# A change to a kernel

A Trainium2 kernel in Tile for eight cores. Each change is traced through the code before it is run; then its result is given, and at the end why.

## The inputs

From the reference program:

~~~python
kernel_name = 'mk_decoder_postln_d1_seqx_r8_f6d164'
~~~

The reference program's inputs, by name, type and shape, before any split over the cores:

~~~text
x: bfloat16 [64, 64, 128]
ctx_1024: bfloat16 [64, 64, 128]
L0_attn_Wqkv: bfloat16 [128, 384]
L0_attn_Wout: bfloat16 [128, 128]
L0_xattn_Wq: bfloat16 [128, 1024]
L0_xattn_bq: bfloat16 [1024]
L0_xattn_Wk: bfloat16 [128, 1024]
L0_xattn_bk: bfloat16 [1024]
L0_xattn_Wv: bfloat16 [128, 1024]
L0_xattn_bv: bfloat16 [1024]
L0_xattn_Wu: bfloat16 [1024, 128]
L0_xattn_bu: bfloat16 [128]
L0_ffn_Wg: bfloat16 [128, 8]
L0_ffn_Ws1: bfloat16 [128, 256]
L0_ffn_Ws3: bfloat16 [128, 256]
L0_ffn_Ws2: bfloat16 [256, 128]
L0_ffn_We1: bfloat16 [8, 128, 256]
L0_ffn_We3: bfloat16 [8, 128, 256]
L0_ffn_We2: bfloat16 [8, 256, 128]
~~~

## The kernel

This version passes the check below.

~~~python
import math
import numpy as np
import ml_dtypes
from concourse import mybir
ACT = mybir.ActivationFunctionType
ALU = mybir.AluOpType
F32 = mybir.dt.float32
BF16 = mybir.dt.bfloat16
F16 = mybir.dt.float16
U32 = mybir.dt.uint32
_MESH = ("core_a", "core_b", "hbm")
_R8 = math.sqrt(8.0)
def input_shard_spec():
    return {"x": (_MESH, None, None), "ctx_1024": (_MESH, None, None)}
def _tables():
    bf = ml_dtypes.bfloat16
    slopes = np.array([2.0 ** (-0.5 * (h + 1)) for h in range(16)], dtype=np.float32)
    k = np.arange(64)[:, None]
    q = np.arange(64)[None, :]
    ab = np.zeros((2, 64, 8, 64), dtype=np.float32)
    for h in range(16):
        ab[h % 2, :, h // 2, :] = np.where(k <= q, _R8 * slopes[h] * (k - q), -65504.0)
    ab = ab.reshape(128, 512).astype(np.float16)
    head = np.arange(128) // 8
    t = np.zeros((128, 142), dtype=np.float32)
    t[:, 0:128] = np.eye(128)
    for p in range(128):
        t[p, 128 + head[p] % 4] = 1.0
        t[p, 132 + (head[p] // 4) % 2] = 1.0
    t[:, 134:142] = np.arange(8)
    return t.astype(bf), ab
def kernel(tc, ins, outs):
    nc = tc.nc
    out = outs[0][:, :, :]
    ins = {k: v[(slice(None),) * len(v.shape)] for k, v in ins.items()}
    x, ctx = ins["x"], ins["ctx_1024"]
    t_id, t_ab = _tables()
    d_id = nc.inline_tensor(t_id, name="tab_id")
    d_ab = nc.inline_tensor(t_ab, name="tab_ab")
    with (
        tc.sbuf_pool(name="const", bufs=1) as cp,
        tc.sbuf_pool(name="act", bufs=1) as ap_,
        tc.sbuf_pool(name="wk", bufs=4) as wk,
        tc.sbuf_pool(name="coll", bufs=1) as xp,
        tc.psum_pool(name="ps", bufs=8) as ps,
    ):
        def bank(shape, name, dt=F32):
            return ps.tile(shape, dt, name=name, tag="s")
        xt = cp.tile([128, 4, 128], BF16, name="xt")
        ct = cp.tile([128, 4, 128], BF16, name="ct")
        cid = cp.tile([128, 142], BF16, name="cid")
        abias = cp.tile([128, 2, 2, 2, 64], F16, name="abias")
        wqkv = cp.tile([128, 384], BF16, name="wqkv")
        wout = cp.tile([128, 128], BF16, name="wout")
        xwq = cp.tile([128, 1024], BF16, name="xwq")
        xwk = cp.tile([128, 1024], BF16, name="xwk")
        xwv = cp.tile([128, 1024], BF16, name="xwv")
        wu = cp.tile([128, 4, 2, 128], BF16, name="wu")
        brow = cp.tile([9, 128], BF16, name="brow")
        bvrow = cp.tile([16, 64], BF16, name="bvrow")
        wg = cp.tile([128, 8], BF16, name="wg")
        w1 = cp.tile([128, 9, 256], BF16, name="w1")
        w3 = cp.tile([128, 9, 256], BF16, name="w3")
        w2 = cp.tile([128, 9, 2, 128], BF16, name="w2")
        ld = nc.sync
        ld.dma_start(out=xt[:], in_=x.flatten_outer_dims().rearrange("(n p) d -> p n d", p=128))
        nc.scalar.dma_start(out=cid[:], in_=d_id[:, :])
        ld.dma_start(out=wqkv[:], in_=ins["L0_attn_Wqkv"][:, :])
        nc.scalar.dma_start(out=abias[:].rearrange("p a b c q -> p (a b c q)"), in_=d_ab[:, :])
        ld.dma_start(out=ct[:], in_=ctx.flatten_outer_dims().rearrange("(n p) d -> p n d", p=128))
        ld.dma_start(out=xwk[:], in_=ins["L0_xattn_Wk"][:, :])
        ld.dma_start(out=xwv[:], in_=ins["L0_xattn_Wv"][:, :])
        ld.dma_start(out=wout[:], in_=ins["L0_attn_Wout"][:, :])
        ld.dma_start(out=brow[0:8, :], in_=ins["L0_xattn_bq"].rearrange("(r p) -> r p", p=128))
        ld.dma_start(out=brow[8:9, :], in_=ins["L0_xattn_bu"].unsqueeze(0))
        ld.dma_start(out=xwq[:], in_=ins["L0_xattn_Wq"][:, :])
        ld.dma_start(out=wg[:], in_=ins["L0_ffn_Wg"][:, :])
        ld.dma_start(out=bvrow[:], in_=ins["L0_xattn_bv"].rearrange("(r p) -> r p", p=64))
        wu5 = ins["L0_xattn_Wu"].rearrange("(j pp h2 dv) m -> pp dv j h2 m", j=4, pp=2, h2=2)
        for pp in range(2):
            for h2 in range(2):
                ld.dma_start(out=wu[pp * 64 : pp * 64 + 64, :, h2, :], in_=wu5[pp, :, :, h2, :])
        ld.dma_start(out=w1[:, 0, :], in_=ins["L0_ffn_Ws1"][:, :])
        ld.dma_start(out=w3[:, 0, :], in_=ins["L0_ffn_Ws3"][:, :])
        ld.dma_start(out=w2[:, 0], in_=ins["L0_ffn_Ws2"].rearrange("(c f) d -> f c d", f=128))
        ld.dma_start(out=w1[:, 1:9, :], in_=ins["L0_ffn_We1"].rearrange("e d f -> d e f"))
        ld.dma_start(out=w3[:, 1:9, :], in_=ins["L0_ffn_We3"].rearrange("e d f -> d e f"))
        ld.dma_start(out=w2[:, 1:9], in_=ins["L0_ffn_We2"].rearrange("e (c f) d -> f e c d", f=128))
        ident = cid[:, 0:128]
        vblk = cp.tile([128, 8, 8, 18], F16, name="vblk")
        nc.vector.memset(vblk[:], 0.0)
        mhalf = cp.tile([128, 1], F32, name="mhalf")
        nc.gpsimd.memset(mhalf[:], -0.5)
        ones1 = cp.tile([1, 128], F16, name="ones1")
        nc.gpsimd.memset(ones1[:], 1.0)
        onesq = cp.tile([128, 128], BF16, name="onesq")
        nc.gpsimd.memset(onesq[:], 1.0)
        nc.gpsimd.memset(vblk[0:64, :, :, 8:9], 1.0)
        nc.gpsimd.memset(vblk[64:128, :, :, 17:18], 1.0)
        xv = cp.tile([128, 4, 16, 65], F16, name="xv")
        nc.gpsimd.memset(xv[:, :, :, 64:65], 1.0)
        cst = cp.tile([128, 14], F32, name="cst")
        nc.vector.tensor_copy(cst[:], cid[:, 128:142])
        idx = cp.tile([128, 136], F16, name="idx")
        nc.gpsimd.tensor_copy(idx[:, 0:128], ident)
        idh = idx[:, 0:128]
        def transpose4(src, name, dt, idn, cpy):
            dst = ap_.tile([128, 512], dt, name=name)
            pt = bank([128, 512], "pt", dt)
            for n in range(4):
                nc.tensor.transpose(pt[:, n * 128 : n * 128 + 128], src[:, n, :], idn)
            cpy(dst[:], pt[:])
            return dst
        xT = transpose4(xt, "xT", BF16, ident, nc.vector.tensor_copy)
        pk = bank([128, 512], "pk")
        nc.tensor.matmul(pk[:], lhsT=wqkv[:, 128:256], rhs=xT[:], start=True, stop=True)
        pq = bank([128, 512], "pq")
        nc.tensor.matmul(pq[:], lhsT=wqkv[:, 0:128], rhs=xT[:], start=True, stop=True)
        ks = ap_.tile([128, 8, 64], F16, name="ks")
        nc.vector.tensor_copy(ks[:].rearrange("p b k -> p (b k)"), pk[:])
        kexp = ap_.tile([128, 8, 4, 64], F16, name="kexp")
        qexp = ap_.tile([128, 2, 512], F16, name="qexp")
        for j in range(2):
            nc.scalar.activation(qexp[:, j, :], pq[:], ACT.Copy, scale=cst[:, 4 + j : 5 + j])
        for j in range(4):
            nc.vector.tensor_scalar(kexp[:, :, j, :], ks[:], cst[:, j : j + 1], None, ALU.mult)
        xdup = ap_.tile([128, 8, 2, 64], BF16, name="xdup")
        for u in range(2):
            nc.gpsimd.tensor_copy(xdup[:, :, u, :], xT[:].rearrange("p (b k) -> p b k", b=8))
        cT = transpose4(ct, "cT", BF16, ident, nc.vector.tensor_copy)
        for hb in range(2):
            pv = bank([128, 4, 128], "pv")
            for b in range(4):
                nc.tensor.matmul(
                    pv[:, b, :],
                    lhsT=xdup[:, 4 * hb + b].rearrange("p u k -> p (u k)"),
                    rhs=wqkv[:, 256:384],
                    start=True,
                    stop=True,
                )
            for h2 in range(2):
                sl = slice(h2 * 64, h2 * 64 + 64)
                cpy = nc.vector.tensor_copy if h2 else nc.scalar.copy
                cpy(
                    vblk[sl, 4 * hb : 4 * hb + 4, :, h2 * 9 : h2 * 9 + 8],
                    pv[sl].rearrange("p b (r u d) -> p b r u d", r=8, u=2)[:, :, :, h2, :],
                )
        def ln_stats(r):
            st = wk.tile([128, 6], F32, name="st")
            nc.vector.bn_stats(st[:], r)
            mv = wk.tile([128, 2], F32, name="mv")
            nc.vector.bn_aggr(mv[:], st[:])
            ve = wk.tile([128, 1], F32, name="ve")
            nc.gpsimd.tensor_scalar(ve[:], mv[:, 1:2], 1e-5, None, ALU.add)
            rs = wk.tile([128, 1], F32, name="rs")
            nc.gpsimd.tensor_tensor(rs[:], ve[:], mhalf[:], ALU.pow)
            return mv, rs
        def ln_apply(dst, r, mv, rs):
            nc.vector.tensor_scalar(dst, r, mv[:, 0:1], rs[:], ALU.subtract, ALU.mult)
        x1T = ap_.tile([128, 512], F16, name="x1T")
        def self_attn(n):
            pT = wk.tile([128, 2, 2, 4, 64], F16, name="pT")
            for G in range(2):
                rows = slice(64 * G, 64 * G + 64)
                sc = bank([128, 2, 4, 64], "sc")
                for u in range(2):
                    b = 2 * n + u
                    for j in range(2):
                        for hh in range(2):
                            nc.tensor.matmul(
                                sc[:, u, 2 * j + hh, :],
                                lhsT=kexp[rows, b, 2 * hh : 2 * hh + 2, :].rearrange("p a k -> p (a k)"),
                                rhs=qexp[rows, j, b * 64 : b * 64 + 64],
                                start=u == 0 and j == 0 and hh == 0,
                                stop=False,
                                skip_group_check=True,
                            )
                nc.tensor.matmul(
                    sc[:].rearrange("p u r q -> p u (r q)"),
                    lhsT=idh,
                    rhs=abias[:, G].rearrange("p j h q -> p (j h q)").unsqueeze(1).to_broadcast([128, 2, 256]),
                    start=False,
                    stop=True,
                    skip_group_check=True,
                )
                nc.scalar.activation(pT[:, G], sc[:], ACT.Exp, scale=1.0 / _R8)
            po = bank([128, 16, 9], "po")
            for u in range(2):
                for p in range(8):
                    nc.tensor.matmul(
                        po[u * 64 : u * 64 + 64, 2 * p : 2 * p + 2, :].rearrange("q h d -> q (h d)"),
                        lhsT=pT[:, p // 4, u, p % 4, :],
                        rhs=vblk[:, 2 * n + u, p, :],
                        start=True,
                        stop=True,
                    )
            rc = wk.tile([128, 16, 1], F32, name="rc")
            nc.vector.reciprocal(rc[:], po[:, :, 8:9])
            on = wk.tile([128, 16, 8], F16, name="on")
            nc.vector.tensor_tensor(on[:], po[:, :, 0:8], rc[:].to_broadcast([128, 16, 8]), ALU.mult)
            poT = bank([128, 128], "poT", F16)
            nc.tensor.transpose(poT[:], on[:].rearrange("p h d -> p (h d)"), idh)
            oT = wk.tile([128, 128], F16, name="oT")
            nc.vector.tensor_copy(oT[:], poT[:])
            pr = bank([128, 128], "pr")
            nc.tensor.matmul(pr[:], lhsT=xT[:, n * 128 : n * 128 + 128], rhs=ident, start=True, stop=False)
            nc.tensor.matmul(pr[:], lhsT=oT[:], rhs=wout[:], start=False, stop=True)
            mv, rs = ln_stats(pr[:])
            x1 = wk.tile([128, 128], F16, name="x1")
            ln_apply(x1[:], pr[:], mv, rs)
            pt = bank([128, 128], "pt1", F16)
            nc.tensor.transpose(pt[:], x1[:], idh)
            nc.vector.tensor_copy(x1T[:, n * 128 : n * 128 + 128], pt[:])
        kT = ap_.tile([128, 8, 512], F16, name="kT")
        def kproj(p):
            pk2 = bank([128, 512], "pk2")
            nc.tensor.matmul(pk2[:], lhsT=xwk[:, p * 128 : p * 128 + 128], rhs=cT[:], start=True, stop=True)
            (nc.vector.tensor_copy if p % 4 == 3 else nc.scalar.copy)(kT[:, p, :], pk2[:])
        def vproj(n):
            for c in range(2):
                pv2 = bank([128, 512], "pv2")
                nc.tensor.matmul(
                    pv2[:], lhsT=cT[:, n * 128 : n * 128 + 128], rhs=xwv[:, c * 512 : c * 512 + 512], start=True, stop=True
                )
                (nc.vector.tensor_copy if c else nc.scalar.copy)(
                    xv[:, n, 8 * c : 8 * c + 8, 0:64], pv2[:].rearrange("p (h d) -> p h d", h=8)
                )
        bcol = cp.tile([128, 9], F32, name="bcol")
        wux = cp.tile([128, 8, 136], F16, name="wux")
        crow = cp.tile([1, 136], F16, name="crow")
        sgb = cp.tile([128, 8], F32, name="sgb")
        def consts():
            pb = bank([128, 9], "pb", BF16)
            nc.tensor.transpose(pb[:], brow[:], ident[0:9, 0:9])
            nc.vector.tensor_copy(bcol[:], pb[:])
        def consts2():
            buT = cp.tile([128, 1], F16, name="buT")
            nc.vector.tensor_copy(buT[:], bcol[:, 8:9])
            nc.gpsimd.tensor_copy(idx[:, 128:136], wg[:])
            psg = bank([128, 8], "psg")
            nc.tensor.matmul(psg[:], lhsT=onesq[:], rhs=wg[:], start=True, stop=True)
            nc.vector.tensor_copy(sgb[:], psg[:])
            bvT = cp.tile([128, 8], F16, name="bvT")
            for pp in range(2):
                pb2 = bank([128, 16], "pb2", BF16)
                nc.tensor.transpose(pb2[pp * 64 : pp * 64 + 64, :], bvrow[:], ident[0:16, 0:16])
                sl = slice(pp * 64, pp * 64 + 64)
                nc.vector.tensor_copy(
                    bvT[sl, :].rearrange("p (j h) -> p j h", j=4),
                    pb2[sl].rearrange("p (j a h) -> p j a h", j=4, a=2)[:, :, pp, :],
                )
            wuT = ap_.tile([128, 8, 128], BF16, name="wuT")
            wu8 = wu[:].rearrange("p j h m -> p (j h) m")
            for c in range(2):
                pw = bank([128, 4, 128], "pwT", BF16)
                for i in range(4):
                    nc.tensor.transpose(pw[:, i, :], wu8[:, 4 * c + i, :], ident)
                nc.vector.tensor_copy(wuT[:, 4 * c : 4 * c + 4, :], pw[:])
            nc.gpsimd.tensor_copy(wux[:, :, 0:128], wu8)
            pwg = bank([128, 8, 8], "pwg")
            for i in range(8):
                nc.tensor.matmul(pwg[:, i, :], lhsT=wuT[:, i, :], rhs=wg[:], start=True, stop=True)
            nc.vector.tensor_copy(wux[:, :, 128:136], pwg[:])
            pc = bank([1, 136], "pc")
            for i in range(8):
                nc.tensor.matmul(pc[:], lhsT=bvT[:, i : i + 1], rhs=wux[:, i, :], start=i == 0, stop=False)
            nc.tensor.matmul(pc[:], lhsT=buT[:], rhs=idx[:], start=False, stop=True)
            nc.vector.tensor_copy(crow[:], pc[:])
        qT = ap_.tile([128, 8, 512], F16, name="qT")
        def qproj(hf):
            ht = slice(hf * 256, hf * 256 + 256)
            for pp in range(4):
                pq2 = bank([128, 2, 256], "pq2")
                for k in range(2):
                    p = 2 * pp + k
                    nc.tensor.matmul(
                        pq2[:, k, :], lhsT=xwq[:, p * 128 : p * 128 + 128], rhs=x1T[:, ht], start=True, stop=True
                    )
                if pp == 3:
                    nc.vector.tensor_tensor(
                        qT[:, 2 * pp : 2 * pp + 2, ht],
                        pq2[:],
                        bcol[:, 2 * pp : 2 * pp + 2].unsqueeze(2).to_broadcast([128, 2, 256]),
                        ALU.add,
                    )
                else:
                    for k in range(2):
                        p = 2 * pp + k
                        nc.scalar.activation(qT[:, p, ht], pq2[:, k, :], ACT.Identity, bias=bcol[:, p : p + 1])
        x2 = ap_.tile([128, 4, 128], F16, name="x2")
        x2T = ap_.tile([128, 512], F16, name="x2T")
        ges = [wk.tile([128, 2, 8], F32, name=f"ge{h}") for h in range(2)]
        gate_exps = []
        def x_attn(n):
            pT = wk.tile([128, 2, 8, 64], F16, name="pT2")
            scs = [bank([128, 8, 64], "sc2") for _ in range(2)]
            for p in range(8):
                for u in range(2):
                    for h2 in range(2):
                        hs = slice(h2 * 64, h2 * 64 + 64)
                        ts = slice((2 * n + u) * 64, (2 * n + u) * 64 + 64)
                        nc.tensor.matmul(
                            scs[h2][u * 64 : u * 64 + 64, p, :], lhsT=kT[hs, p, ts], rhs=qT[hs, p, ts], start=True, stop=True
                        )
            for h2 in range(2):
                nc.scalar.activation(pT[:, h2], scs[h2][:], ACT.Exp, scale=0.125)
            oT = wk.tile([128, 4, 2, 2, 64], F16, name="oT2")
            for u in range(2):
                us = slice(u * 64, u * 64 + 64)
                on = wk.tile([128, 8, 64], F16, name="on2")
                for c in range(2):
                    po = bank([128, 4, 65], "po2")
                    for pi in range(4):
                        p = 4 * c + pi
                        for h2 in range(2):
                            nc.tensor.matmul(
                                po[h2 * 64 : h2 * 64 + 64, pi, :],
                                lhsT=pT[us, h2, p, :],
                                rhs=xv[us, n, 2 * p + h2, :],
                                start=True,
                                stop=True,
                            )
                    rc = wk.tile([128, 4, 1], F32, name="rc2")
                    nc.vector.reciprocal(rc[:], po[:, :, 64:65])
                    nc.vector.tensor_tensor(
                        on[:, 4 * c : 4 * c + 4, :], po[:, :, 0:64], rc[:].to_broadcast([128, 4, 64]), ALU.mult
                    )
                pt = bank([128, 512], "pt2", F16)
                for j in range(4):
                    nc.tensor.transpose(
                        pt[:, j * 128 : j * 128 + 128], on[:, 2 * j : 2 * j + 2, :].rearrange("p a d -> p (a d)"), idh
                    )
                nc.scalar.copy(oT[:, :, :, u, :], pt[:].rearrange("p (j h q) -> p j h q", j=4, h=2))
            pr = bank([128, 136], "pr2")
            nc.tensor.matmul(pr[:], lhsT=x1T[:, n * 128 : n * 128 + 128], rhs=idx[:], start=True, stop=False)
            nc.tensor.matmul(pr[:], lhsT=ones1[:], rhs=crow[:], start=False, stop=False)
            for i in range(8):
                nc.tensor.matmul(
                    pr[:],
                    lhsT=oT[:, i // 2, i % 2].rearrange("p u q -> p (u q)"),
                    rhs=wux[:, i, :],
                    start=False,
                    stop=i == 7,
                )
            mv, rs = ln_stats(pr[:, 0:128])
            t8 = wk.tile([128, 8], F32, name="t8")
            nc.vector.scalar_tensor_tensor(t8[:], sgb[:], mv[:, 0:1], pr[:, 128:136], ALU.mult, ALU.subtract)
            ge = ges[n // 2]
            gate_exps.append(nc.scalar.activation(ge[:, n % 2, :], t8[:], ACT.Exp, scale=rs[:]))
            ln_apply(x2[:, n, :], pr[:, 0:128], mv, rs)
            pt = bank([128, 128], "pt3", F16)
            nc.tensor.transpose(pt[:], x2[:, n, :], idh)
            nc.vector.tensor_copy(x2T[:, n * 128 : n * 128 + 128], pt[:])
        iota = cst[:, 6:14]
        wts = []
        def gates(hf):
            ge = ges[hf]
            g1 = wk.tile([128, 2, 8], F32, name="g1")
            nc.vector.tensor_scalar(g1[:], ge[:], 1.0, None, ALU.add)
            gt = wk.tile([128, 2, 8], F32, name="gt")
            nc.vector.reciprocal(gt[:], g1[:])
            m8 = wk.tile([128, 2, 8], F32, name="m8")
            i8 = wk.tile([128, 2, 8], U32, name="i8")
            for t in range(2):
                nc.vector.max(m8[:, t, :], gt[:, t, :])
                nc.vector.max_index(i8[:, t, :], m8[:, t, :], gt[:, t, :])
            sm = wk.tile([128, 2, 1], F32, name="sm")
            nc.vector.tensor_tensor(sm[:], m8[:, :, 0:1], m8[:, :, 1:2], ALU.add)
            rm = wk.tile([128, 2, 1], F32, name="rm")
            nc.vector.reciprocal(rm[:], sm[:])
            vn = wk.tile([128, 2, 2], F32, name="vn")
            nc.vector.scalar_tensor_tensor(
                vn[:], m8[:, :, 0:2], 1.0 / 3.0, rm[:].to_broadcast([128, 2, 2]), ALU.mult, ALU.mult
            )
            eq = wk.tile([128, 2, 2, 8], F32, name="eq")
            nc.vector.tensor_tensor(
                eq[:],
                iota.unsqueeze(1).unsqueeze(1).to_broadcast([128, 2, 2, 8]),
                i8[:, :, 0:2].unsqueeze(3).to_broadcast([128, 2, 2, 8]),
                ALU.is_equal,
            )
            nc.vector.tensor_tensor(eq[:], eq[:], vn[:].unsqueeze(3).to_broadcast([128, 2, 2, 8]), ALU.mult)
            wt = wk.tile([128, 2, 8], F16, name="wt")
            nc.vector.tensor_tensor(wt[:], eq[:, :, 0, :], eq[:, :, 1, :], ALU.add)
            wts.append(wt)
        xs = ap_.tile([128, 2, 8, 256], F16, name="xs")
        def weigh(hf):
            ht = slice(hf * 256, hf * 256 + 256)
            for e2 in range(4):
                pw = bank([128, 2, 256], "pw")
                for k in range(2):
                    for t in range(2):
                        nc.tensor.matmul(
                            pw[:, k, t * 128 : t * 128 + 128],
                            lhsT=wts[hf][:, t, 2 * e2 + k : 2 * e2 + k + 1].to_broadcast([128, 128]),
                            rhs=idh,
                            start=True,
                            stop=True,
                        )
                wb = wk.tile([128, 2, 256], F16, name="wb")
                nc.scalar.copy(wb[:], pw[:])
                nc.vector.tensor_tensor(
                    xs[:, hf, 2 * e2 : 2 * e2 + 2, :], wb[:], x2T[:, ht].unsqueeze(1).to_broadcast([128, 2, 256]), ALU.mult
                )
        mine = xp.tile([128, 2, 256], BF16, name="mine")
        every = xp.tile([128, 2, 8, 256], BF16, name="every")
        def ffn(hf):
            ht = slice(hf * 256, hf * 256 + 256)
            py = bank([128, 2, 128], "py")
            for t in range(2):
                nc.tensor.matmul(
                    py[:, t, :],
                    lhsT=x2T[:, hf * 256 + t * 128 : hf * 256 + t * 128 + 128],
                    rhs=idh,
                    start=t == 0,
                    stop=False,
                    skip_group_check=True,
                )
            for e in range(9):
                pa = bank([128, 512], "pa")
                for c in range(2):
                    nc.tensor.matmul(
                        pa[:, c * 256 : c * 256 + 256],
                        lhsT=w1[:, e, c * 128 : c * 128 + 128],
                        rhs=x2T[:, ht],
                        start=True,
                        stop=True,
                    )
                pb = bank([128, 512], "pbb")
                rb = x2T[:, ht] if e == 0 else xs[:, hf, e - 1, :]
                for c in range(2):
                    nc.tensor.matmul(
                        pb[:, c * 256 : c * 256 + 256], lhsT=w3[:, e, c * 128 : c * 128 + 128], rhs=rb, start=True, stop=True
                    )
                sl = wk.tile([128, 512], BF16, name="sl")
                ins_ = nc.scalar.activation(sl[:], pa[:], ACT.Silu)
                silus.append(ins_)
                hh = wk.tile([128, 2, 256], BF16, name="hh")
                hv = hh[:].rearrange("p c t -> p (c t)")
                if e == 0:
                    nc.vector.scalar_tensor_tensor(hv, pb[:], 1.0 / 3.0, sl[:], ALU.mult, ALU.mult)
                else:
                    nc.vector.tensor_tensor(hv, pb[:], sl[:], ALU.mult)
                for c in range(2):
                    for t in range(2):
                        nc.tensor.matmul(
                            py[:, t, :],
                            lhsT=hh[:, c, t * 128 : t * 128 + 128],
                            rhs=w2[:, e, c, :],
                            start=False,
                            stop=e == 8 and c == 1,
                            skip_group_check=True,
                        )
            for t in range(2):
                mv, rs = ln_stats(py[:, t, :])
                ln_apply(mine[:, hf, t * 128 : t * 128 + 128], py[:, t, :], mv, rs)
        silus = []
        for p in range(2):
            kproj(p)
        self_attn(0)
        consts()
        self_attn(1)
        for p in range(2, 8):
            kproj(p)
        vproj(0)
        vproj(1)
        self_attn(2)
        self_attn(3)
        qproj(0)
        consts2()
        x_attn(0)
        x_attn(1)
        vproj(2)
        vproj(3)
        qproj(1)
        x_attn(2)
        x_attn(3)
        gates(0)
        gates(1)
        weigh(0)
        weigh(1)
        of = out.flatten_outer_dims().rearrange("(r f n p) d -> f p r n d", p=128, f=2, n=2)
        with tc.collective(replica_groups=[list(range(8))], shared_outs=[every[:]], sems=2) as cc:
            for hf in range(2):
                ffn(hf)
                inc = cc.remote_dma_broadcast_einops(
                    every[:, hf], mine[:, hf], remote_sem=cc.sems[hf], repeat="R p f -> S p R f"
                )
                cc.wait_inc(cc.sems[hf], inc, acquire=[every[:, hf]])
                for n, eng in enumerate((nc.sync, nc.scalar)):
                    eng.dma_start(out=of[hf, :, :, n, :], in_=every[:, hf, :, n * 128 : n * 128 + 128])
        for g in gate_exps:
            pass
~~~

## The check

Each version is built for the chip and then run in the instruction-level simulator with its race detector on. The run must end, and the outputs must be finite and agree with the reference within bounds. A version can fail by a data race, a semaphore race, a deadlock, NaN or inf, wrong values, a read of memory that it has not written, or a refusal by the build. The simulator fills memory that was never written with NaN and refuses most reads of bytes that still belong to an earlier tile. Tile gives a tile its slot at its first write; tiles of one tag take their slots in the order in which the code first writes them, while other ready work may be reordered; a deadlock over slots is found when the kernel is built.

## Change 1, to the kernel above

~~~diff
--- before.py
+++ after.py
@@ -158,7 +158,10 @@
         def ln_apply(dst, r, mv, rs):
             nc.vector.tensor_scalar(dst, r, mv[:, 0:1], rs[:], ALU.subtract, ALU.mult)
         x1T = ap_.tile([128, 512], F16, name="x1T")
+        done = set()
         def self_attn(n):
+            for _ in range(n):
+                yield
             pT = wk.tile([128, 2, 2, 4, 64], F16, name="pT")
             for G in range(2):
                 rows = slice(64 * G, 64 * G + 64)
@@ -184,6 +187,7 @@
                     skip_group_check=True,
                 )
                 nc.scalar.activation(pT[:, G], sc[:], ACT.Exp, scale=1.0 / _R8)
+            yield
             po = bank([128, 16, 9], "po")
             for u in range(2):
                 for p in range(8):
@@ -198,19 +202,24 @@
             nc.vector.reciprocal(rc[:], po[:, :, 8:9])
             on = wk.tile([128, 16, 8], F16, name="on")
             nc.vector.tensor_tensor(on[:], po[:, :, 0:8], rc[:].to_broadcast([128, 16, 8]), ALU.mult)
+            yield
             poT = bank([128, 128], "poT", F16)
             nc.tensor.transpose(poT[:], on[:].rearrange("p h d -> p (h d)"), idh)
             oT = wk.tile([128, 128], F16, name="oT")
             nc.vector.tensor_copy(oT[:], poT[:])
+            yield
             pr = bank([128, 128], "pr")
             nc.tensor.matmul(pr[:], lhsT=xT[:, n * 128 : n * 128 + 128], rhs=ident, start=True, stop=False)
             nc.tensor.matmul(pr[:], lhsT=oT[:], rhs=wout[:], start=False, stop=True)
             mv, rs = ln_stats(pr[:])
+            yield
             x1 = wk.tile([128, 128], F16, name="x1")
             ln_apply(x1[:], pr[:], mv, rs)
+            yield
             pt = bank([128, 128], "pt1", F16)
             nc.tensor.transpose(pt[:], x1[:], idh)
             nc.vector.tensor_copy(x1T[:, n * 128 : n * 128 + 128], pt[:])
+            done.add(("self", n))
         kT = ap_.tile([128, 8, 512], F16, name="kT")
         def kproj(p):
             pk2 = bank([128, 512], "pk2")
@@ -256,18 +265,24 @@
                 for i in range(4):
                     nc.tensor.transpose(pw[:, i, :], wu8[:, 4 * c + i, :], ident)
                 nc.vector.tensor_copy(wuT[:, 4 * c : 4 * c + 4, :], pw[:])
-            nc.gpsimd.tensor_copy(wux[:, :, 0:128], wu8)
+            nc.vector.tensor_copy(wux[:, :, 0:128], wu8)
+            yield
+            yield
             pwg = bank([128, 8, 8], "pwg")
             for i in range(8):
                 nc.tensor.matmul(pwg[:, i, :], lhsT=wuT[:, i, :], rhs=wg[:], start=True, stop=True)
             nc.vector.tensor_copy(wux[:, :, 128:136], pwg[:])
+            yield
             pc = bank([1, 136], "pc")
             for i in range(8):
                 nc.tensor.matmul(pc[:], lhsT=bvT[:, i : i + 1], rhs=wux[:, i, :], start=i == 0, stop=False)
             nc.tensor.matmul(pc[:], lhsT=buT[:], rhs=idx[:], start=False, stop=True)
             nc.vector.tensor_copy(crow[:], pc[:])
+            done.add("consts")
         qT = ap_.tile([128, 8, 512], F16, name="qT")
         def qproj(hf):
+            while not {("self", 2 * hf), ("self", 2 * hf + 1)} <= done:
+                yield
             ht = slice(hf * 256, hf * 256 + 256)
             for pp in range(4):
                 pq2 = bank([128, 2, 256], "pq2")
@@ -287,11 +302,18 @@
                     for k in range(2):
                         p = 2 * pp + k
                         nc.scalar.activation(qT[:, p, ht], pq2[:, k, :], ACT.Identity, bias=bcol[:, p : p + 1])
+                if pp % 2:
+                    yield
+            done.add(("q", hf))
         x2 = ap_.tile([128, 4, 128], F16, name="x2")
         x2T = ap_.tile([128, 512], F16, name="x2T")
         ges = [wk.tile([128, 2, 8], F32, name=f"ge{h}") for h in range(2)]
-        gate_exps = []
         def x_attn(n):
+            while not {("q", n // 2), "kv"} <= done:
+                yield
+            if n % 2:
+                yield
+                yield
             pT = wk.tile([128, 2, 8, 64], F16, name="pT2")
             scs = [bank([128, 8, 64], "sc2") for _ in range(2)]
             for p in range(8):
@@ -305,7 +327,9 @@
             for h2 in range(2):
                 nc.scalar.activation(pT[:, h2], scs[h2][:], ACT.Exp, scale=0.125)
             oT = wk.tile([128, 4, 2, 2, 64], F16, name="oT2")
+            ons = []
             for u in range(2):
+                yield
                 us = slice(u * 64, u * 64 + 64)
                 on = wk.tile([128, 8, 64], F16, name="on2")
                 for c in range(2):
@@ -325,12 +349,19 @@
                     nc.vector.tensor_tensor(
                         on[:, 4 * c : 4 * c + 4, :], po[:, :, 0:64], rc[:].to_broadcast([128, 4, 64]), ALU.mult
                     )
+                ons.append(on)
+            for u in range(2):
+                yield
+                on = ons[u]
                 pt = bank([128, 512], "pt2", F16)
                 for j in range(4):
                     nc.tensor.transpose(
                         pt[:, j * 128 : j * 128 + 128], on[:, 2 * j : 2 * j + 2, :].rearrange("p a d -> p (a d)"), idh
                     )
                 nc.scalar.copy(oT[:, :, :, u, :], pt[:].rearrange("p (j h q) -> p j h q", j=4, h=2))
+            yield
+            while "consts" not in done:
+                yield
             pr = bank([128, 136], "pr2")
             nc.tensor.matmul(pr[:], lhsT=x1T[:, n * 128 : n * 128 + 128], rhs=idx[:], start=True, stop=False)
             nc.tensor.matmul(pr[:], lhsT=ones1[:], rhs=crow[:], start=False, stop=False)
@@ -343,17 +374,22 @@
                     stop=i == 7,
                 )
             mv, rs = ln_stats(pr[:, 0:128])
+            yield
             t8 = wk.tile([128, 8], F32, name="t8")
             nc.vector.scalar_tensor_tensor(t8[:], sgb[:], mv[:, 0:1], pr[:, 128:136], ALU.mult, ALU.subtract)
             ge = ges[n // 2]
-            gate_exps.append(nc.scalar.activation(ge[:, n % 2, :], t8[:], ACT.Exp, scale=rs[:]))
+            nc.scalar.activation(ge[:, n % 2, :], t8[:], ACT.Exp, scale=rs[:])
+            done.add(("ge", n))
             ln_apply(x2[:, n, :], pr[:, 0:128], mv, rs)
+            yield
             pt = bank([128, 128], "pt3", F16)
             nc.tensor.transpose(pt[:], x2[:, n, :], idh)
             nc.vector.tensor_copy(x2T[:, n * 128 : n * 128 + 128], pt[:])
+            done.add(("x2", n))
         iota = cst[:, 6:14]
-        wts = []
         def gates(hf):
+            while not {("x2", 2 * hf), ("x2", 2 * hf + 1)} <= done:
+                yield
             ge = ges[hf]
             g1 = wk.tile([128, 2, 8], F32, name="g1")
             nc.vector.tensor_scalar(g1[:], ge[:], 1.0, None, ALU.add)
@@ -382,9 +418,10 @@
             nc.vector.tensor_tensor(eq[:], eq[:], vn[:].unsqueeze(3).to_broadcast([128, 2, 2, 8]), ALU.mult)
             wt = wk.tile([128, 2, 8], F16, name="wt")
             nc.vector.tensor_tensor(wt[:], eq[:, :, 0, :], eq[:, :, 1, :], ALU.add)
-            wts.append(wt)
+            yield
+            yield from weigh(hf, wt)
         xs = ap_.tile([128, 2, 8, 256], F16, name="xs")
-        def weigh(hf):
+        def weigh(hf, wt):
             ht = slice(hf * 256, hf * 256 + 256)
             for e2 in range(4):
                 pw = bank([128, 2, 256], "pw")
@@ -392,7 +429,7 @@
                     for t in range(2):
                         nc.tensor.matmul(
                             pw[:, k, t * 128 : t * 128 + 128],
-                            lhsT=wts[hf][:, t, 2 * e2 + k : 2 * e2 + k + 1].to_broadcast([128, 128]),
+                            lhsT=wt[:, t, 2 * e2 + k : 2 * e2 + k + 1].to_broadcast([128, 128]),
                             rhs=idh,
                             start=True,
                             stop=True,
@@ -402,6 +439,8 @@
                 nc.vector.tensor_tensor(
                     xs[:, hf, 2 * e2 : 2 * e2 + 2, :], wb[:], x2T[:, ht].unsqueeze(1).to_broadcast([128, 2, 256]), ALU.mult
                 )
+                yield
+            done.add(("xs", hf))
         mine = xp.tile([128, 2, 256], BF16, name="mine")
         every = xp.tile([128, 2, 8, 256], BF16, name="every")
         def ffn(hf):
@@ -416,7 +455,7 @@
                     stop=False,
                     skip_group_check=True,
                 )
-            for e in range(9):
+            def up(e):
                 pa = bank([128, 512], "pa")
                 for c in range(2):
                     nc.tensor.matmul(
@@ -426,21 +465,24 @@
                         start=True,
                         stop=True,
                     )
+                sl = wk.tile([128, 512], BF16, name="sl")
+                nc.scalar.activation(sl[:], pa[:], ACT.Silu)
+                return sl
+            def gate(e, sl):
                 pb = bank([128, 512], "pbb")
                 rb = x2T[:, ht] if e == 0 else xs[:, hf, e - 1, :]
                 for c in range(2):
                     nc.tensor.matmul(
                         pb[:, c * 256 : c * 256 + 256], lhsT=w3[:, e, c * 128 : c * 128 + 128], rhs=rb, start=True, stop=True
                     )
-                sl = wk.tile([128, 512], BF16, name="sl")
-                ins_ = nc.scalar.activation(sl[:], pa[:], ACT.Silu)
-                silus.append(ins_)
                 hh = wk.tile([128, 2, 256], BF16, name="hh")
                 hv = hh[:].rearrange("p c t -> p (c t)")
                 if e == 0:
                     nc.vector.scalar_tensor_tensor(hv, pb[:], 1.0 / 3.0, sl[:], ALU.mult, ALU.mult)
                 else:
                     nc.vector.tensor_tensor(hv, pb[:], sl[:], ALU.mult)
+                return hh
+            def down(e, hh):
                 for c in range(2):
                     for t in range(2):
                         nc.tensor.matmul(
@@ -451,43 +493,61 @@
                             stop=e == 8 and c == 1,
                             skip_group_check=True,
                         )
+            sls, hhs = {}, {}
+            for i in range(9 + 3):
+                if i < 9:
+                    sls[i] = up(i)
+                if 0 <= i - 1 < 9:
+                    if i == 2:
+                        while ("xs", hf) not in done:
+                            yield
+                    hhs[i - 1] = gate(i - 1, sls.pop(i - 1))
+                if 0 <= i - 3:
+                    down(i - 3, hhs.pop(i - 3))
+                yield
             for t in range(2):
                 mv, rs = ln_stats(py[:, t, :])
                 ln_apply(mine[:, hf, t * 128 : t * 128 + 128], py[:, t, :], mv, rs)
-        silus = []
-        for p in range(2):
-            kproj(p)
-        self_attn(0)
-        consts()
-        self_attn(1)
-        for p in range(2, 8):
-            kproj(p)
-        vproj(0)
-        vproj(1)
-        self_attn(2)
-        self_attn(3)
-        qproj(0)
-        consts2()
-        x_attn(0)
-        x_attn(1)
-        vproj(2)
-        vproj(3)
-        qproj(1)
-        x_attn(2)
-        x_attn(3)
-        gates(0)
-        gates(1)
-        weigh(0)
-        weigh(1)
+        def kv():
+            for p in range(8):
+                kproj(p)
+                if p == 3:
+                    consts()
+                if p % 2:
+                    yield
+            for n in range(4):
+                vproj(n)
+                yield
+            done.add("kv")
+        def run(threads):
+            while threads:
+                alive = []
+                for t in threads:
+                    try:
+                        next(t)
+                        alive.append(t)
+                    except StopIteration:
+                        pass
+                threads = alive
+        run(
+            [self_attn(n) for n in range(4)]
+            + [kv()]
+            + [qproj(0), qproj(1)]
+            + [x_attn(0), x_attn(1)]
+            + [consts2()]
+            + [x_attn(2), x_attn(3)]
+            + [gates(0)]
+        )
         of = out.flatten_outer_dims().rearrange("(r f n p) d -> f p r n d", p=128, f=2, n=2)
         with tc.collective(replica_groups=[list(range(8))], shared_outs=[every[:]], sems=2) as cc:
-            for hf in range(2):
-                ffn(hf)
+            def send(hf):
                 inc = cc.remote_dma_broadcast_einops(
                     every[:, hf], mine[:, hf], remote_sem=cc.sems[hf], repeat="R p f -> S p R f"
                 )
                 cc.wait_inc(cc.sems[hf], inc, acquire=[every[:, hf]])
                 for n, eng in enumerate((nc.sync, nc.scalar)):
                     eng.dma_start(out=of[hf, :, :, n, :], in_=every[:, hf, :, n * 128 : n * 128 + 128])
-        for g in gate_exps:
-            pass
+            run([gates(1), ffn(0)])
+            send(0)
+            run([ffn(1)])
+            send(1)
~~~

### Trace

1. The diff in order.
- `self_attn` becomes a generator with a stagger of `n` yields. `pr`, `mv` and `rs` now cross a yield, and `done.add(("self", n))` closes it.
- `consts2`: `nc.gpsimd.tensor_copy(wux...)` becomes `nc.vector`. Yields are added before `pwg` and `pc`, and `done.add("consts")` at the end. Its opening lines are untouched.
- `qproj` waits for two `self` marks and yields after odd `pp`.
- `x_attn` waits for `("q", n // 2)` and `"kv"`, staggers odd `n`, holds two `on2` tiles in `ons`, waits for `"consts"`, and holds `pr2`, `mv` and `rs` across a yield.
- `gates` waits for `x2` and passes `wt` to `weigh`, which yields and marks `xs`.
- `ffn` is split into `up`, `gate` and `down`, skewed by 1 and 3 trips. Tags `sl`, `hh`, `pa`, `pbb`, `py`.
- `kv` collects `kproj`, `consts`, `vproj`. `run` is a round robin. The collective body becomes `send`.

2. PSUM, tag `s`, 8 slots. Which tiles stay open across a yield? In `self_attn` only `pr`, from `ln_stats(pr[:])` to `ln_apply(x1[:], pr[:], mv, rs)` one round later. With stagger `n`, thread 0 comes first in each round and applies before thread 1 writes its own `pr`, so about one is open. In `x_attn` only `pr2` crosses, for one round, so at most four. `py` stays open through one `ffn`, and the two `ffn` calls are in separate `run` calls. All other banks are read out in the segment that fills them. Five or fewer lasting holds out of eight leave slots turning over, so no slot cycle appears here.

3. Tag `on2` has 4 slots. Does `ons` overrun it? Take `x_attn(0)` with its scores in round R: tiles are written in R+1 and R+2, and transposed in R+3 and R+4. `x_attn(1)` sees the same marks in round R, yields twice, does scores in R+2, and writes `on2` in R+3 and R+4. In R+3 thread 0 transposes its first tile before thread 1 writes one, so the pair never holds more than 2. The pair 2, 3 behaves alike, so the total is at most 4. If `x_attn(2)` were to start in round R as well, the open count at R+2 is 4, and at R+3 thread 0's release precedes thread 1's write. It fits exactly.

4. Tags `pT2` and `oT2`: four tiles each in all, four slots, even while waiting for `"consts"`. `mv` and `rs`: opened by `ln_stats`, closed one round later; at most four `x_attn` threads at once. Fits.

5. `ffn` trips. i=0: `up(0)`. i=1: `up(1)`, `gate(0)`. i=2: `up(2)`, waits for `xs`, `gate(1)`, which reads `xs[:, hf, 0, :]`. i=3: `up(3)`, `gate(2)`, `down(0)`, so three `hh` are open before `down(0)`. i=11: `down(8)` only, with `stop`. `sl` has two open. Four slots hold both. The first `py` matmul keeps `start=t == 0`, and the `e` order of `down` is 0 to 8, so the accumulation is as before.

6. `weigh` for half 0 finishes in the first `run`, because `gates(0)` is in that list, so `xs` half 0 exists before `ffn(0)`. Half 1 is made by `gates(1)`, exhausted in the second `run`, before `ffn(1)`. `ge` is read only after both `x2` marks, each set after the `ge` write. Closed.

7. The changed copy `nc.vector.tensor_copy(wux[:, :, 0:128], wu8)` has one SBUF input and an SBUF output, BF16 to F16, which VectorE can do.

8. Rounds of the first `run`. The list is four `self_attn`, `kv`, two `qproj`, `x_attn(0)`, `x_attn(1)`, `consts2`, then the rest. Question: what must be written before `consts2` first runs? `consts2` has no leading wait: no hunk touches its head, and the first added `yield` stands after the `wux` copy. So round 1 issues its head, including `nc.vector.tensor_copy(buT[:], bcol[:, 8:9])`.

9. Who writes `bcol`? Only `nc.vector.tensor_copy(bcol[:], pb[:])` inside `consts()`, which is now called only in `kv` under `if p == 3`. Round 1 of `kv`: `kproj(0)`, p=0, no yield; `kproj(1)`, p=1, `if p % 2: yield`. It stops there. Round 2: `kproj(2)`, `kproj(3)`, then `consts()`. So in program order the read of `bcol[:, 8:9]` in round 1 precedes the only write in round 2. Before the change, `consts()` ran between `self_attn(0)` and `self_attn(1)`, and `consts2()` far later.

10. Can the scheduler repair the order? Dependencies come from traced accesses. The read comes first with no earlier writer, so the later write is ordered after it as a write-after-read, not before it. The read meets bytes with no writer at all. Nothing closes this.

11. Where would the value go? `buT` feeds `lhsT=buT[:]` into `pc`, then `crow`, then each `pr2`, so unwritten bytes would also carry NaN into the outputs, but the read itself comes first.

12. Other round 1 reads of `consts2`: `wg`, `bvrow`, `wu`, `ident`, `onesq`, `idx`, all loaded or set before the threads. `qproj` also reads `bcol`, but only after `("self", 1)`, several rounds past round 2. Those are sound.

13. Weighing: slot counts, the skewed `ffn` and the marks hold. One fault is certain on every schedule: `consts2` reads `bcol` in round 1, one round before `consts()` writes it. The forecast is a read of never-written memory, met ahead of any NaN in an output.

Verdict before the run: it reads memory that it has not written, or goes out of bounds (chance of passing: 4 in 100).

### Result

The version read memory that it had not written, or went out of bounds.

~~~text
concourse.bass_interp.WorkerFailure: Worker process crashed during simulation: 1 (exit code 1), 2 (exit code 1), 3 (exit code 1), 4 (exit code 1), 5 (exit code 1), 6 (exit code 1), 7 (exit code 1), 8 (exit code 1)
Worker 1 raised RuntimeError: Attempt to read data for sbuf tensor bcol_211 (id: 37) accessed memory that's uninitialized
(The other workers' errors are in this exception's `raised`, and on stderr.)
~~~

## Trying a fix

Steps 8 to 10 found it: the message's `bcol_211` is the tile that `consts2` reads at `bcol[:, 8:9]` in round 1, before `consts()` writes it in round 2. A repair must make `consts2` wait for a mark set by that write.

~~~diff
--- before.py
+++ after.py
@@ -243,5 +243,8 @@
             nc.tensor.transpose(pb[:], brow[:], ident[0:9, 0:9])
             nc.vector.tensor_copy(bcol[:], pb[:])
+            done.add("bcol")
         def consts2():
+            while "bcol" not in done:
+                yield
             buT = cp.tile([128, 1], F16, name="buT")
             nc.vector.tensor_copy(buT[:], bcol[:, 8:9])
~~~

`kv` stands before `consts2` in the list, so in round 2 the mark is set and `consts2` then reads a written `bcol`. It marks `"consts"` in round 5, before any `x_attn` thread can start in round 9, so no new wait cycle arises. The starts of `x_attn` are unchanged, and tag `on2` peaks at 4 of its 4 slots in round 13. The remaining risk is a slot or ordering fault that the first failure hid. Chance of passing: 88 in 100.

The patched version passed the check.

The run confirms that the mark closes the read of `bcol` before its write, and that no other fault stopped the check; the patched version was not run on a chip. The patch cures the fault. It gives up one round: the head of `consts2` moves from round 1 to round 2. The wait is not the only repair, although the text before the patch says that one must be made so: calling `consts()` before `run` would be another place to mend, not tried.

## Why change 1 failed

The deciding rule comes from the code: a Python generator emits instructions in the order in which it is resumed, and dependencies follow the traced accesses, so a read traced first has no producer to wait for. In the passing kernel the call `consts()` stood far above `consts2()`, which protected these lines.

A chip would be harmed (not run): `buT` would take whatever bytes were there, passing through `pc` and `crow` into every `pr2`.

The trace in hindsight. The forecast before the run of change 1 was right, and steps 8 and 9 decided it. Two side remarks are false, and neither bears on the verdict. Step 12 lists `idx` among the round 1 reads of `consts2`, but round 1 only writes `idx[:, 128:136]` there, and the read of `idx` comes with `pc`, in round 4 of the failing version. Step 1 calls `pa`, `pbb` and `py` tags, but `bank` gives them all the tag `s`, as step 2 has it. The result confirms a read of unwritten memory as the failure met first, which settles step 10. Step 11's NaN path stays not run, since the simulator stopped at the read. The slot counts of steps 2 to 5 were tested when the failing version was built, since a deadlock over slots is found there and this version got as far as the simulation; the patched version passed, which supports them too.

To carry over. When straight-line emission is turned into round-robin generators, list for each generator what it reads in each segment between yields, the one before its first yield included, and check that each writer is emitted in an earlier round or earlier in the same round, or that the reader waits for a flag set after the write.
